# A change to a kernel

A Trainium2 kernel in Tile for eight cores. Each change is traced through the code before it is run; then its result is given, and at the end why.

## The inputs

From the reference program:

~~~python
kernel_name = 'mk_perceiver_d1_seqx_r4_887c45'
~~~

The reference program's inputs, by name, type and shape, before any split over the cores:

~~~text
x: bfloat16 [16, 64, 1024]
ctx_1024: bfloat16 [16, 1601, 256]
mask_SxS2_ff0: bfloat16 [64, 1601]
L0_attn_w_gate: bfloat16 [2752, 1024]
L0_attn_w_up: bfloat16 [2752, 1024]
L0_attn_w_down: bfloat16 [1024, 2752]
L0_ffn_router_w: bfloat16 [8, 1024]
L0_ffn_router_b: bfloat16 [8]
L0_ffn_A: bfloat16 [8, 16, 1024]
L0_ffn_Bm: bfloat16 [8, 1024, 16]
~~~

## The kernel

This version passes the check below.

~~~python
import contextlib
import math
from concourse import mybir
import concourse.bass as bass
from concourse.masks import make_identity
from concourse.libnrt import PhysicalAddress, get_dma_mask_from_physical, logical_to_physical_core_id
A = mybir.AluOpType
F = mybir.ActivationFunctionType
X = mybir.AxisListType.X
BF = mybir.dt.bfloat16
FP = mybir.dt.float32
ALL = [list(range(8))]
T = 1601
NC = 13
TP = NC * 128
I = 2752
NB = 22
KZ = 1376
CH = [(c * 512, min(512, I - c * 512)) for c in range(6)]
EPS = 1e-5
FORCE = False
def input_shard_spec():
    eight = ("core_a", "core_b", "hbm")
    return {
        "x": (eight, None, None),
        "ctx_1024": (eight, None, None),
        "L0_attn_w_gate": (None, eight),
        "L0_attn_w_up": (None, eight),
        "L0_attn_w_down": (eight, None),
    }
def kernel(tc, ins, outs):
    nc = tc.nc
    x_d = ins["x"].rearrange("b s d -> (b s) d")
    ctx_d = ins["ctx_1024"]
    mask_d = ins["mask_SxS2_ff0"][:, :]
    V, S_, G, P = nc.vector, nc.scalar, nc.gpsimd, nc.tensor
    outer = contextlib.ExitStack()
    order = contextlib.ExitStack()
    order.enter_context(tc.manual_schedule(engines={P.engine, S_.engine, V.engine}))
    keep = outer.enter_context(tc.sbuf_pool(name="keep", bufs=1))
    pmisc = outer.enter_context(tc.psum_pool(name="pmisc", bufs=2))
    wreg = outer.enter_context(tc.sbuf_pool(name="wreg", bufs=1))
    ident = keep.tile([128, 128], BF, name="ident")
    negh = keep.tile([128, 1], FP, name="negh")
    ones = keep.tile([128, 1], FP, name="ones")
    x_sb = keep.tile([128, 1024], BF, name="x_sb")
    x1 = keep.tile([128, 1024], FP, name="x1")
    wg = keep.tile([128, 8, I], BF, name="wg")
    t_wd = keep.tile([128, NB, 128], BF, name="t_wd")
    art = keep.tile([128, 8, 136], BF, name="art")
    bmt = keep.tile([128, 128, 8], BF, name="bmt")
    rb = keep.tile([1, 8], BF, name="rb")
    onesb = keep.tile([1, 128], BF, name="onesb")
    rall = keep.tile([128, 32], FP, name="rall")
    res = keep.tile([128, 2, 512], BF, name="res")
    bad = keep.tile([128, 4], FP, name="bad")
    badi = keep.tile([1, 1], mybir.dt.int32, name="badi")
    io = keep.tile([128, 8], FP, name="io")
    dum = keep.tile([128, 1], FP, name="dum")
    warm = keep.tile([128, 128], BF, name="warm")
    xn = keep.tile([128, 1024], BF, name="xn")
    xt = keep.tile([128, 8, 128], BF, name="xt")
    nb = keep.tile([128, 1], FP, name="nb")
    def half():
        return pmisc.tile([128, 1024], BF, name="half", tag="misc")
    def keep_warm(out, n):
        for _ in range(n):
            P.transpose(out[:, 0:128], warm[:], warm[:])
    def stats_done(pool, st, scale, tag):
        mv = pool.tile([128, 2], FP, name="mv" + tag)
        V.bn_aggr(mv[:], st[:])
        ve = pool.tile([128, 1], FP, name="ve" + tag)
        k = 1.0 / (scale * scale)
        V.tensor_scalar(ve[:], mv[:, 1:2], k, EPS * k, op0=A.mult, op1=A.add)
        rs = pool.tile([128, 1], FP, name="rs" + tag)
        G.tensor_tensor(rs[:], ve[:], negh[:], A.pow)
        return mv[:, 0:1], rs[:]
    def q_stats(pool, tag):
        st = pool.tile([128, 2, 6], FP, name="st" + tag)
        for h in range(2):
            V.bn_stats(st[:, h, :], x_sb[:, h * 512:(h + 1) * 512])
        return stats_done(pool, st, 1.0 / math.sqrt(32.0), tag)
    def q_cols(q, mr, c0, c1):
        V.tensor_scalar(q[:, c0:c1], x_sb[:, c0:c1], mr[0], mr[1], op0=A.subtract, op1=A.mult)
    def m_zero(m):
        for par in range(2):
            for b in range(2):
                r0 = par * 64 + b * 32
                V.memset(m[r0:r0 + 32, par::2, (1 - b) * 256:(2 - b) * 256], 0.0)
    def m_ident(m, groups, copy):
        for g in groups:
            o0 = (1 - g % 2) * 64
            copy(m[o0:o0 + 64, g, :].rearrange("p (k s) -> p k s", k=8),
                 ident[o0:o0 + 64, o0:o0 + 64].unsqueeze(1).to_broadcast([64, 8, 64]))
    def m_part(m, mi, q, qp, g, engs):
        par = g % 2
        for b in range(2):
            r0 = par * 64 + b * 32
            for r in range(4):
                h = g * 4 + r
                P.transpose(qp[r0:r0 + 32, r * 64:(r + 1) * 64], q[b * 64:(b + 1) * 64, h * 32:(h + 1) * 32],
                            ident[b * 64:(b + 1) * 64, b * 64:(b + 1) * 64])
        for b in range(2):
            r0 = par * 64 + b * 32
            engs[b](m[r0:r0 + 32, mi, b * 256:(b + 1) * 256], qp[r0:r0 + 32, 0:256])
    def keys(s, si, c2, kp, c0, c1, evac):
        for c in range(c0, c1):
            kk = 128 if c < 12 else 65
            P.transpose(kp[:, (c - c0) * 128:(c - c0) * 128 + kk], c2[0:kk, c].rearrange("p g b d -> p (g b d)"), ident[0:kk, 0:kk])
        n1 = min(T, c1 * 128)
        for par in range(2):
            lo = par * 64
            evac[par](s[lo:lo + 64, 2 * si + par, c0 * 128:n1], kp[lo:lo + 64, 0:n1 - c0 * 128])
    vv = (V.tensor_copy, V.tensor_copy)
    vs = (V.tensor_copy, S_.copy)
    with contextlib.ExitStack() as es:
        att = es.enter_context(tc.sbuf_pool(name="att", bufs=1))
        twp = es.enter_context(tc.sbuf_pool(name="twp", bufs=2))
        ppool = es.enter_context(tc.sbuf_pool(name="pp", bufs=4))
        psc = es.enter_context(tc.psum_pool(name="psc", bufs=2))
        pav = es.enter_context(tc.psum_pool(name="pav", bufs=2))
        s_t = att.tile([128, 8, TP], BF, name="s_t")
        v_t = att.tile([128, NC, 8, 2, 33], BF, name="v_t")
        m_t = att.tile([128, 8, 512], BF, name="m_t")
        q = att.tile([128, 1024], BF, name="q")
        st1 = att.tile([128, 8, 6], FP, name="st1")
        c_t = wreg.tile([128, NC, 2, 256], BF, name="c_t", offset=0)
        c2s = [wreg.tile([128, NC, 2, 2, 32], BF, name="c2_%d" % k, offset=13312 + 3328 * k) for k in range(2)]
        c2s += [wreg.tile([128, NC, 2, 2, 32], BF, name="c2_%d" % k, offset=31232 + 3328 * (k - 2)) for k in range(2, 4)]
        wn_g = wreg.tile([128, NB, 128], BF, name="wn_g", offset=19968)
        wn_u = wreg.tile([128, NB, 128], BF, name="wn_u", offset=25600)
        wn_d = att.tile([128, I], BF, name="wn_d")
        an = att.tile([128, 1024], BF, name="an")
        bn = att.tile([128, 8, 8, 16], BF, name="bn")
        bn2 = att.tile([128, 8, 8, 16], BF, name="bn2")
        rn = att.tile([8, 1024], BF, name="rn")
        nc.sync.dma_start(out=x_sb[:, 0:512], in_=x_d[:, 0:512])
        nc.scalar.dma_start(out=x_sb[:, 512:1024], in_=x_d[:, 512:1024])
        V.memset(dum[:], 0.0)
        S_.activation(dum[:], dum[:], F.Exp)
        V.memset(warm[:], 0.0)
        keep_warm(half(), 36)
        G.memset(ident[:], 0.0)
        G.memset(s_t[:, :, T:TP], 0.0)
        def load_c(c0, c1):
            for b in range(2):
                nc.sync.dma_start(out=c_t[:, c0:c1, b, :],
                                  in_=ctx_d[b, c0 * 128:c1 * 128, :].rearrange("(c p) d -> p c d", p=128))
        load_c(0, 4)
        nc.sync.dma_start(out=s_t[64:128, 0, 0:T], in_=mask_d)
        load_c(4, 8)
        load_c(8, 12)
        nc.sync.dma_start(out=c_t[0:65, 12, :, :], in_=ctx_d[:, 1536:T, :].rearrange("b p d -> p b d"))
        nc.sync.dma_start(out=s_t[0:64, 1, 0:T], in_=mask_d)
        for w, name in ((wn_g, "L0_attn_w_gate"), (wn_u, "L0_attn_w_up")):
            nc.sync.dma_start(out=w[:, 0:21, :], in_=ins[name][0:2688, :].rearrange("(p j) h -> p j h", p=128))
            nc.sync.dma_start(out=w[0:64, 21, :], in_=ins[name][2688:I, :])
        nc.sync.dma_start(out=wn_d[:], in_=ins["L0_attn_w_down"][:, :])
        nc.sync.dma_start(out=an[:], in_=ins["L0_ffn_A"].rearrange("e r d -> (e r) d"))
        nc.sync.dma_start(out=rn[:], in_=ins["L0_ffn_router_w"][:, :])
        nc.sync.dma_start(out=bn[:].rearrange("p e c r -> p e (c r)"),
                          in_=ins["L0_ffn_Bm"].rearrange("e (p c) r -> p e (c r)", p=128))
        for g in range(2, 8):
            lo = (1 - g % 2) * 64
            nc.sync.dma_start(out=s_t[lo:lo + 64, g, 0:T], in_=mask_d)
        nc.sync.dma_start(out=rb[:], in_=ins["L0_ffn_router_b"][:].unsqueeze(0))
        make_identity(nc, ident[:], nomemset=True)
        G.memset(negh[:], -0.5)
        G.memset(ones[:], 1.0)
        G.memset(onesb[:], 1.0)
        G.iota(io[:], pattern=[[1, 8]], base=0, channel_multiplier=0, allow_small_or_imprecise_dtypes=True)
        G.memset(v_t[:, :, :, :, 32:33], 1.0)
        G.memset(t_wd[64:128, NB - 1, :], 0.0)
        m_zero(m_t)
        def values(g, c0, c1, copy):
            if c0 < 12:
                copy(v_t[:, c0:min(c1, 12), g, :, 0:32], c_t[:, c0:min(c1, 12), :, g * 32:(g + 1) * 32])
            if c1 == NC:
                copy(v_t[0:65, 12, g, :, 0:32], c_t[0:65, 12, :, g * 32:(g + 1) * 32])
        def regroup(pr, c0, c1, copy):
            c2 = c2s[pr]
            for b in range(2):
                src = c_t[:, :, b, pr * 64:(pr + 1) * 64].rearrange("p c (g d) -> p c g d", g=2)
                if c0 < 12:
                    copy(c2[:, c0:min(c1, 12), :, b, :], src[:, c0:min(c1, 12)])
                if c1 == NC:
                    copy(c2[0:65, 12, :, b, :], src[0:65, 12])
        def job_keys(pr, c0, c1):
            kp = half()
            keys(s_t, pr, c2s[pr], kp, c0, c1, vv)
        def job_m(g, engs=vv):
            qp = half()
            m_part(m_t, g, q, qp, g, engs)
        mr = q_stats(att, "1")
        m_ident(m_t, (0,), S_.copy)
        regroup(0, 0, 4, V.tensor_copy)
        q_cols(q, mr, 0, 128)
        kp = psc.tile([128, 2048], BF, name="kp", tag="sp")
        for c in range(4):
            P.transpose(kp[:, c * 128:(c + 1) * 128], c2s[0][:, c].rearrange("p g b d -> p (g b d)"), ident[:])
        V.tensor_copy(s_t[0:64, 0, 0:512], kp[0:64, 0:512])
        m_part(m_t, 0, q, half(), 0, vv)
        V.tensor_copy(s_t[64:128, 1, 0:512], kp[64:128, 0:512])
        gg = G.tensor_copy
        for c0, c1 in ((0, 4), (4, 8), (8, NC)):
            values(0, c0, c1, gg)
        m_ident(m_t, (1,), gg)
        regroup(1, 0, NC, gg)
        values(1, 0, NC, gg)
        m_ident(m_t, (2, 3), gg)
        values(2, 0, NC, gg)
        regroup(2, 0, NC, gg)
        values(3, 0, NC, gg)
        m_ident(m_t, (4, 5), gg)
        values(4, 0, NC, gg)
        regroup(3, 0, NC, gg)
        values(5, 0, NC, gg)
        m_ident(m_t, (6, 7), gg)
        values(6, 0, NC, gg)
        values(7, 0, NC, gg)
        gg(bn2[:], bn[:].rearrange("p e c r -> p c e r"))
        jobs = []
        def prep_gu(w, tw):
            for j0 in range(0, NB, 4):
                def job(j0=j0):
                    wp = half()
                    n = 0
                    for j in range(j0, min(j0 + 4, NB)):
                        kk = 128 if j < 21 else 64
                        P.transpose(wp[:, n:n + kk], w[0:kk, j, :], ident[0:kk, 0:kk])
                        n += kk
                    V.tensor_copy(tw[:, j0 * 128:j0 * 128 + n], wp[:, 0:n])
                jobs.append(job)
        def prep_d(w):
            for j0 in range(0, NB, 4):
                def job(j0=j0):
                    wp = half()
                    for n, j in enumerate(range(j0, min(j0 + 4, NB))):
                        src = w[:, j:2688:21] if j < 21 else w[:, 2688:I]
                        P.transpose(wp[0:(128 if j < 21 else 64), n * 128:(n + 1) * 128], src, ident[:])
                    j1 = min(j0 + 4, 21)
                    V.tensor_copy(t_wd[:, j0:j1, :], wp[:, 0:(j1 - j0) * 128].rearrange("p (j h) -> p j h", h=128))
                    if j0 + 4 > 21:
                        V.tensor_copy(t_wd[0:64, 21, :], wp[0:64, (21 - j0) * 128:(22 - j0) * 128])
                jobs.append(job)
        def gather(dst, src):
            with tc.collective(replica_groups=ALL, shared_outs=[dst[:]], sems=1) as cc:
                inc = cc.remote_dma_broadcast_einops(dst[:], src, remote_sem=cc.sems[0], repeat="R p f -> S p R f")
                cc.wait_inc(cc.sems[0], inc, acquire=[dst[:]])
        def expert_weights():
            ap, bp, rp = half(), half(), pav.tile([128, 1024], BF, name="rp", tag="av")
            for h in range(8):
                P.transpose(ap[:, h * 128:(h + 1) * 128], an[:, h * 128:(h + 1) * 128], ident[:])
            for c in range(8):
                P.transpose(bp[:, c * 128:(c + 1) * 128], bn2[:, c].rearrange("p e r -> p (e r)"), ident[:])
            for h in range(8):
                P.transpose(rp[:, h * 8:(h + 1) * 8], rn[:, h * 128:(h + 1) * 128], ident[0:8, 0:8])
            S_.copy(art[:, :, 0:128], ap[:].rearrange("p (h e) -> p h e", h=8))
            S_.copy(bmt[:], bp[:].rearrange("q (c p) -> q p c", c=8))
            S_.copy(art[:, :, 128:136], rp[:, 0:64].rearrange("p (h e) -> p h e", h=8))
            S_.activation(dum[:], dum[:], F.Silu)
            keep_warm(pav.tile([128, 1024], BF, name="wp", tag="av"), 28)
        tw_g = twp.tile([128, I], BF, name="tw_g", tag="tw")
        tw_u = twp.tile([128, I], BF, name="tw_u", tag="tw")
        wus = []
        def gather_u():
            wus.append(wreg.tile([128, 8, I], BF, name="wu", offset=0))
            gather(wus[0], tw_u[:])
        def pair_jobs(pr):
            jobs.append(lambda: job_m(2 * pr))
            jobs.append(lambda: job_m(2 * pr + 1))
            for c0, c1 in ((0, 4), (4, 8), (8, 11), (11, NC)):
                jobs.append(lambda c0=c0, c1=c1: job_keys(pr, c0, c1))
        def job_piece(c0, c1):
            regroup(0, c0, c1, V.tensor_copy)
            job_keys(0, c0, c1)
        def job_first():
            q_cols(q, mr, 128, 512)
            job_m(1)
            q_cols(q, mr, 512, 1024)
        jobs.append(lambda: job_piece(4, 8))
        jobs.append(lambda: job_piece(8, 12))
        jobs.append(lambda: job_piece(12, NC))
        jobs.append(job_first)
        pair_jobs(1)
        prep_gu(wn_g, tw_g)
        pair_jobs(2)
        jobs.insert(len(jobs) - 6, lambda: gather(wg, tw_g[:]))
        prep_gu(wn_u, tw_u)
        pair_jobs(3)
        jobs.append(gather_u)
        prep_d(wn_d)
        units = [(g, c) for g in range(8) for c in range(NC)]
        avs = {}
        def scores(u):
            sp = psc.tile([128, 2, 512], FP, name="sp", tag="sp")
            for k in range(2):
                g, c = units[u + k]
                P.matmul(sp[:, k, :], s_t[:, g, c * 128:(c + 1) * 128], m_t[:, g, :], start=True, stop=True)
            pt = ppool.tile([128, 2, 512], BF, name="pt")
            S_.activation(pt[:], sp[:], F.Exp)
            return pt
        def finish(g):
            av = avs.pop(g)
            rec = rall[:, g * 4:(g + 1) * 4]
            tmp = twp.tile([128, 4, 32], FP, name="tmp")
            V.reciprocal(rec, av[:, :, 32])
            for b in range(2):
                for k in range(2):
                    lo = k * 64
                    V.tensor_tensor(tmp[b * 64:b * 64 + 64].rearrange("p (a k) d -> p a k d", k=2)[:, :, k, :],
                                    av[lo:lo + 64, 2 * b:2 * b + 2, 0:32],
                                    rec[lo:lo + 64, 2 * b:2 * b + 2].unsqueeze(2).to_broadcast([64, 2, 32]), A.mult)
            V.tensor_tensor(x1[:, g * 128:(g + 1) * 128], tmp[:].rearrange("p r d -> p (r d)"),
                            x_sb[:, g * 128:(g + 1) * 128], A.add)
            V.bn_stats(st1[:, g, :], x1[:, g * 128:(g + 1) * 128])
        def apply_v(u, pt, k):
            g, c = units[u + k]
            if c == 0:
                avs[g] = pav.tile([128, 4, 33], FP, name="av", tag="av")
            kk = 128 if c < 12 else 65
            for i in range(4):
                P.matmul(avs[g][:, i, :], pt[0:kk, k, i * 128:(i + 1) * 128], v_t[0:kk, c, g, i // 2, :],
                         start=(c == 0 and i == 0), stop=(c == NC - 1 and i == 3))
            if c == NC - 1:
                finish(g)
            return c == NC - 1
        pend = []
        for u in range(0, len(units), 2):
            pt = scores(u)
            pend += [(u, pt, 0), (u, pt, 1)]
            last = False
            while len(pend) > 4:
                last = apply_v(*pend.pop(0)) or last
            if jobs and u > 0 and not last:
                jobs.pop(0)()
        while pend:
            apply_v(*pend.pop(0))
        assert not jobs
        expert_weights()
        wu = wus[0]
        mean2, rs2 = stats_done(keep, st1, 1.0, "2")
    wdp = outer.enter_context(tc.sbuf_pool(name="wdp", bufs=1))
    wd = wdp.tile([128, 8, NB * 128], BF, name="wd")
    gather(wd, t_wd[:].rearrange("p j h -> p (j h)"))
    def dense(mean, rs, exact, hook=None):
        es = contextlib.ExitStack()
        t = "e" if exact else "f"
        ffn = es.enter_context(tc.sbuf_pool(name="ffn" + t, bufs=1))
        pmm = es.enter_context(tc.psum_pool(name="pmm" + t, bufs=4))
        ptr = es.enter_context(tc.psum_pool(name="ptr" + t, bufs=2))
        def norm_t(src, mean, rs, second):
            if second is not V:
                V.scalar_tensor_tensor(nb[:], mean, -1.0, rs, op0=A.mult, op1=A.mult)
            V.tensor_scalar(xn[:, 0:512], src[:, 0:512], mean, rs, op0=A.subtract, op1=A.mult)
            if second is V:
                V.tensor_scalar(xn[:, 512:1024], src[:, 512:1024], mean, rs, op0=A.subtract, op1=A.mult)
            else:
                S_.activation(xn[:, 512:1024], src[:, 512:1024], F.Identity, bias=nb[:], scale=rs)
            for k, eng in ((0, V.tensor_copy), (1, V.tensor_copy if second is V else S_.copy)):
                tp = ptr.tile([128, 1024], BF, name="tp", tag="tp")
                for h in range(4):
                    P.transpose(tp[:, h * 128:(h + 1) * 128], xn[:, (4 * k + h) * 128:(4 * k + h + 1) * 128], ident[:])
                eng(xt[:, 4 * k:4 * k + 4, :], tp[:, 0:512].rearrange("p (h n) -> p h n", h=4))
        norm_t(x1, mean, rs, V)
        s = ffn.tile([128, I], BF, name="s")
        sT = ffn.tile([128, NB, 128], BF, name="sT")
        ab = ffn.tile([128, I], BF, name="ab")
        u_ = ffn.tile([128, I], BF, name="u_")
        junk = ffn.tile([128, I], BF, name="junk")
        acc = ffn.tile([128, 6], FP, name="acc")
        unit = ffn.tile([128, 1], FP, name="unit")
        mid = ffn.tile([128, 17], FP, name="mid")
        cnt = ffn.tile([128, 24], FP, name="cnt")
        dd = ffn.tile([128, 24], FP, name="dd")
        stp = ffn.tile([128, 16], FP, name="stp")
        lim = ffn.tile([128, 12], FP, name="lim")
        def count(n, at, col, start=0.0):
            V.tensor_scalar(junk[:, 0:n], ab[:, 0:n], at, start, op0=A.is_le, op1=A.add, accum_out=cnt[:, col:col + 1])
            return cnt[:, col:col + 1]
        def bisect(steps, n, k):
            for i, w in enumerate(steps):
                V.tensor_scalar(dd[:, i:i + 1], count(n, mid[:, i:i + 1], i), float(k), -0.5, op0=A.is_lt, op1=A.add)
                V.scalar_tensor_tensor(mid[:, i + 1:i + 2], dd[:, i:i + 1], stp[:, i:i + 1], mid[:, i:i + 1],
                                       op0=A.mult, op1=A.add)
            return mid[:, len(steps):len(steps) + 1]
        def search_start(n, start, steps):
            V.reduce_sum(unit[:], acc[:, 0:(n + 511) // 512], axis=X)
            V.tensor_scalar(unit[:], unit[:], 1.0 / n, None, op0=A.mult)
            V.tensor_scalar(mid[:, 0:1], unit[:], start, None, op0=A.mult)
            for i, w in enumerate(steps):
                G.tensor_scalar(stp[:, i:i + 1], unit[:], 2.0 * w, None, op0=A.mult)
        def secant(t, n, k):
            lo, hi, slope, inv = (lim[:, i:i + 1] for i in range(4, 8))
            V.scalar_tensor_tensor(lo, unit[:], -0.1, t, op0=A.mult, op1=A.add)
            V.scalar_tensor_tensor(hi, unit[:], 0.1, t, op0=A.mult, op1=A.add)
            cl = count(n, lo, 16)
            ch = count(n, hi, 17)
            V.tensor_scalar(dd[:, 17:18], cl, -1.0, float(k), op0=A.mult, op1=A.add)
            V.tensor_tensor(dd[:, 16:17], ch, cl, A.subtract)
            V.tensor_scalar(dd[:, 16:17], dd[:, 16:17], 1.0, 5.0, op0=A.max, op1=A.mult)
            V.reciprocal(inv, dd[:, 16:17])
            V.tensor_tensor(slope, inv, unit[:], A.mult)
            V.scalar_tensor_tensor(lim[:, 8:9], dd[:, 17:18], slope, lo, op0=A.mult, op1=A.add)
            V.tensor_scalar(inv, slope, -float(n) / I, None, op0=A.mult)
            return lim[:, 8:9], inv
        def newton(t, inv, i, damp):
            slope = inv
            if damp != 1.0:
                slope = lim[:, i - 8:i - 7]
                G.tensor_scalar(slope, inv, damp, None, op0=A.mult)
            V.scalar_tensor_tensor(lim[:, i:i + 1], count(I, t, i, -float(KZ)), slope, t, op0=A.mult, op1=A.add)
            return lim[:, i:i + 1]
        def project(w, c0, n):
            ps = pmm.tile([128, 512], FP, name="ps")
            for h in range(8):
                P.matmul(ps[:, 0:n], xt[:, h, :], w[:, h, c0:c0 + n], start=(h == 0), stop=(h == 7))
            return ps
        for k, (c0, n) in enumerate(CH):
            ps = project(wg, c0, n)
            S_.activation(s[:, c0:c0 + n], ps[:, 0:n], F.Silu)
            S_.activation(ab[:, c0:c0 + n], s[:, c0:c0 + n], F.Abs, accum_out=acc[:, k:k + 1])
            if not exact and k == 0:
                search_start(512, 0.8, (0.4, 0.2, 0.1))
                th = bisect((0.4, 0.2, 0.1), 512, 256)
            if not exact and k == 2:
                th, inv = secant(th, 1536, 768)
        if exact:
            search_start(I, 1.0, [0.5 ** k for k in range(1, 17)])
            th = bisect([0.5 ** k for k in range(1, 17)], I, KZ)
        else:
            for i, damp in ((9, 1.0), (10, 0.7), (11, 0.5)):
                th = newton(th, inv, i, damp)
        dps = []
        def down(q, j0):
            if j0 == 0:
                dps.append(pmm.tile([128, 512], FP, name="ps"))
            a, b = ((0, 4), (4, 6), (6, 8))[q]
            for j in range(j0, min(j0 + 4, NB)):
                kk = 128 if j < 21 else 64
                P.matmul(dps[q][:, 0:(b - a) * 128].rearrange("p (r h) -> p r h", r=b - a), sT[0:kk, j, :],
                         wd[0:kk, a:b, j * 128:(j + 1) * 128], start=(j == 0), stop=(j == NB - 1))
        def blocks(k):
            j0 = 4 * k
            tp = ptr.tile([128, 1024], BF, name="tp", tag="tp")
            j1 = min(j0 + 4, 21)
            for n, j in enumerate(range(j0, min(j0 + 4, NB))):
                kk = 128 if j < 21 else 64
                P.transpose(tp[0:kk, n * 128:(n + 1) * 128], u_[:, j * 128:j * 128 + kk], ident[:])
            S_.copy(sT[:, j0:j1, :], tp[:, 0:(j1 - j0) * 128].rearrange("p (j n) -> p j n", n=128))
            if j0 + 4 > 21:
                S_.copy(sT[0:64, 21, :], tp[0:64, (21 - j0) * 128:(22 - j0) * 128])
        def up(k):
            c0, n = CH[k]
            ps = project(wu, c0, n)
            if k < 3:
                S_.copy(u_[:, c0:c0 + n], ps[:, 0:n])
                G.tensor_tensor(u_[:, c0:c0 + n], u_[:, c0:c0 + n], s[:, c0:c0 + n], A.mult)
            return ps
        def select(k, ps):
            c0, n = CH[k]
            if k < 3:
                V.scalar_tensor_tensor(u_[:, c0:c0 + n], ab[:, c0:c0 + n], th, u_[:, c0:c0 + n], op0=A.is_gt, op1=A.mult)
            else:
                V.tensor_tensor(u_[:, c0:c0 + n], ps[:, 0:n], s[:, c0:c0 + n], A.mult)
        def mask(k):
            c0, n = CH[k]
            V.scalar_tensor_tensor(s[:, c0:c0 + n], ab[:, c0:c0 + n], th, s[:, c0:c0 + n], op0=A.is_gt, op1=A.mult)
        pss = [up(k) for k in range(4)]
        if hook:
            hook()
        select(0, None)
        mask(3)
        select(3, pss[3])
        select(1, None)
        blocks(0)
        pss.append(up(4))
        blocks(3)
        blocks(1)
        mask(4)
        mask(5)
        select(4, pss[4])
        select(2, None)
        pss.append(up(5))
        select(5, pss[5])
        blocks(2)
        down(0, 0)
        blocks(4)
        down(0, 4)
        blocks(5)
        for j0 in (8, 12, 16, 20):
            down(0, j0)
        st2 = ffn.tile([128, 4, 6], FP, name="st2")
        def residual(q):
            a, b = ((0, 512), (512, 768), (768, 1024))[q]
            V.tensor_tensor(x1[:, a:b], dps[q][:, 0:b - a], x1[:, a:b], A.add)
            for c in range(a, b, 256):
                V.bn_stats(st2[:, c // 256, :], x1[:, c:c + 256])
        if not exact:
            V.tensor_scalar(lim[:, 0:1], unit[:], 2.0 ** -7, None, op0=A.mult)
            V.scalar_tensor_tensor(lim[:, 2:3], th, 2.0 ** -6, lim[:, 0:1], op0=A.mult, op1=A.max)
            V.tensor_tensor(lim[:, 0:1], th, lim[:, 2:3], A.subtract)
            V.tensor_tensor(lim[:, 1:2], th, lim[:, 2:3], A.add)
            below, above = count(I, lim[:, 0:1], 18), count(I, lim[:, 1:2], 19)
            V.tensor_scalar(bad[:, 2:3], below, float(KZ), None, op0=A.is_lt)
            V.tensor_scalar(bad[:, 3:4], above, float(KZ), None, op0=A.is_ge)
            jk = ffn.tile([128, 32], FP, name="jk")
            V.tensor_scalar(jk[:], rall[:], 1e-30, None, op0=A.is_gt, op1=A.add, accum_out=bad[:, 0:1])
            V.tensor_scalar(jk[:], rall[:], 1e30, None, op0=A.is_lt, op1=A.add, accum_out=bad[:, 1:2])
            good = ffn.tile([128, 1], FP, name="good")
            V.reduce_sum(good[:], bad[:], axis=X)
            V.tensor_scalar(good[:], good[:], 65.5, None, op0=A.is_gt)
            fp = ptr.tile([128, 1], FP, name="fp", tag="tp")
            P.matmul(fp[0:1, :], good[:], ones[:], start=True, stop=True)
            V.tensor_copy(badi[:], fp[0:1, :])
        for q in (1, 2):
            for j0 in range(0, NB, 4):
                down(q, j0)
        for q in range(3):
            residual(q)
        keep_warm(half(), 34)
        norm_t(x1, *stats_done(ffn, st2, 1.0, "3"), S_)
        hp = pmm.tile([128, 512], FP, name="ps")
        for h in range(8):
            P.matmul(hp[:, 0:136], xt[:, h, :], art[:, h, :], start=(h == 0), stop=False)
        P.matmul(hp[:, 128:136], onesb[:], rb[:], start=False, stop=True)
        lg = hp[:, 128:136]
        keep_warm(half(), 24)
        top = ffn.tile([128, 8], FP, name="top")
        idx = ffn.tile([128, 8], mybir.dt.uint32, name="idx")
        idf = ffn.tile([128, 2], FP, name="idf")
        gt = ffn.tile([128, 2], FP, name="gt")
        we = ffn.tile([128, 4, 8], FP, name="we")
        V.max(top[:], lg)
        V.tensor_tensor(gt[:, 0:1], top[:, 0:1], top[:, 1:2], A.subtract)
        S_.activation(gt[:, 1:2], gt[:, 0:1], F.Tanh, scale=0.5)
        V.max_index(idx[:], top[:], lg)
        V.tensor_copy(idf[:], idx[:, 0:2])
        for k in range(2):
            V.tensor_scalar(we[:, k, :], io[:], idf[:, k:k + 1], 0.25, op0=A.is_equal, op1=A.mult)
        V.tensor_tensor(we[:, 2, :], we[:, 0, :], we[:, 1, :], A.subtract)
        V.tensor_tensor(we[:, 3, :], we[:, 0, :], we[:, 1, :], A.add)
        V.scalar_tensor_tensor(we[:, 0, :], we[:, 2, :], gt[:, 1:2], we[:, 3, :], op0=A.mult, op1=A.add)
        hw = ffn.tile([128, 8, 16], BF, name="hw")
        V.tensor_tensor(hw[:], hp[:, 0:128].rearrange("p (e r) -> p e r", e=8),
                        we[:, 0, :].unsqueeze(2).to_broadcast([128, 8, 16]), A.mult)
        tp = ptr.tile([128, 1024], BF, name="tp", tag="tp")
        P.transpose(tp[:, 0:128], hw[:].rearrange("p e r -> p (e r)"), ident[:])
        hwt = ffn.tile([128, 128], BF, name="hwt")
        V.tensor_copy(hwt[:], tp[:, 0:128])
        for h in range(2):
            op = pmm.tile([128, 512], FP, name="ps")
            P.matmul(op[:], hwt[:], bmt[:, h * 64:(h + 1) * 64, :].rearrange("q p c -> q (p c)"), start=True, stop=True)
            V.tensor_tensor(res[:, h, :], op[:], x1[:, h * 512:(h + 1) * 512], A.add)
        es.close()
    def attention_exact():
        es = contextlib.ExitStack()
        fa = es.enter_context(tc.sbuf_pool(name="fa", bufs=1))
        ps_ = es.enter_context(tc.psum_pool(name="fps", bufs=1))
        qe = fa.tile([128, 1024], BF, name="qe")
        q_cols(qe, q_stats(fa, "x"), 0, 1024)
        sp = fa.tile([128, 2, TP], BF, name="spe")
        vp = fa.tile([128, NC, 2, 2, 33], BF, name="vpe")
        c2 = fa.tile([128, NC, 2, 2, 32], BF, name="c2e")
        mp = fa.tile([128, 2, 512], BF, name="mpe")
        pr_ = fa.tile([128, TP], BF, name="pre")
        pT = fa.tile([128, NC, 128], BF, name="pTe")
        sm = fa.tile([128, 8], FP, name="sme")
        tm = fa.tile([128, 32], FP, name="tme")
        st = fa.tile([128, 8, 6], FP, name="ste")
        m_zero(mp)
        m_ident(mp, range(2), V.tensor_copy)
        V.memset(sp[:, :, T:TP], 0.0)
        V.memset(vp[:, :, :, :, 32:33], 1.0)
        V.memset(pr_[:, T:TP], 0.0)
        nc.sync.dma_start(out=sp[64:128, 0, 0:T], in_=mask_d)
        nc.sync.dma_start(out=sp[0:64, 1, 0:T], in_=mask_d)
        for pr in range(4):
            for b in range(2):
                for g in range(2):
                    col = pr * 64 + g * 32
                    nc.sync.dma_start(out=c2[:, 0:12, g, b, :],
                                      in_=ctx_d[b, 0:1536, col:col + 32].rearrange("(c p) d -> p c d", p=128))
                    nc.sync.dma_start(out=c2[0:65, 12, g, b, :], in_=ctx_d[b, 1536:T, col:col + 32])
            for g in range(2):
                V.tensor_copy(vp[:, 0:12, g, :, 0:32], c2[:, 0:12, g])
                V.tensor_copy(vp[0:65, 12, g, :, 0:32], c2[0:65, 12, g])
            kp = ps_.tile([128, 2048], BF, name="kpe", tag="big")
            keys(sp, 0, c2, kp, 0, NC, vv)
            for g in range(2):
                m_part(mp, g, qe, half(), 2 * pr + g, vv)
            for g in range(2):
                for i in range(4):
                    sc = ps_.tile([128, 4, 512], FP, name="sce", tag="sc")
                    for k in range(4):
                        n = min(512, T - k * 512)
                        P.matmul(sc[:, k, 0:n], mp[:, g, i * 128:(i + 1) * 128], sp[:, g, k * 512:k * 512 + n],
                                 start=True, stop=True)
                        V.reduce_max(sm[:, k:k + 1], sc[:, k, 0:n], axis=X)
                    V.reduce_max(sm[:, 4:5], sm[:, 0:4], axis=X)
                    V.tensor_scalar(sm[:, 5:6], sm[:, 4:5], -1.0, None, op0=A.mult)
                    for k in range(4):
                        n = min(512, T - k * 512)
                        S_.activation(pr_[:, k * 512:k * 512 + n], sc[:, k, 0:n], F.Exp, bias=sm[:, 5:6])
                    for c0, c1 in ((0, 4), (4, 8), (8, 12), (12, NC)):
                        tp = half()
                        for c in range(c0, c1):
                            P.transpose(tp[:, (c - c0) * 128:(c - c0 + 1) * 128], pr_[:, c * 128:(c + 1) * 128], ident[:])
                        V.tensor_copy(pT[:, c0:c1, :], tp[:, 0:(c1 - c0) * 128].rearrange("p (c n) -> p c n", n=128))
                    av = pmisc.tile([128, 33], FP, name="ave", tag="misc")
                    b = i // 2
                    for c in range(NC):
                        kk = 128 if c < 12 else 65
                        P.matmul(av[:], pT[0:kk, c, :], vp[0:kk, c, g, b, :], start=(c == 0), stop=(c == NC - 1))
                    V.reciprocal(sm[:, 6:7], av[:, 32:33])
                    for k in range(2):
                        lo, bo = k * 64, b * 64
                        col = ((2 * pr + g) * 4 + (i % 2) * 2 + k) * 32
                        V.tensor_scalar(tm[bo:bo + 64, :], av[lo:lo + 64, 0:32], sm[lo:lo + 64, 6:7], None, op0=A.mult)
                        V.tensor_tensor(x1[bo:bo + 64, col:col + 32], tm[bo:bo + 64, :], x_sb[bo:bo + 64, col:col + 32], A.add)
        for g in range(8):
            V.bn_stats(st[:, g, :], x1[:, g * 128:(g + 1) * 128])
        out = stats_done(keep, st, 1.0, "y")
        es.close()
        return out
    every = tc.dram_tile([2, 8, 128, 512], BF, name="every")
    o_d = outs[0].rearrange("(r b) s d -> (b s) r d", r=8)
    for h in range(2):
        nc.sync.dma_start(out=every[h].rearrange("r p f -> p r f"),
                          in_=wg[:, h, 0:512].unsqueeze(1).to_broadcast([128, 8, 512]))
    coll = tc.collective(replica_groups=ALL, shared_outs=[every[:]], sems=2)
    ccs = []
    dense(mean2, rs2, False, lambda: ccs.append(coll.__enter__()))
    cc = ccs[0]
    order.close()
    if FORCE:
        V.memset(badi[:], 0)
    ok = nc.values_load(badi[0:1, 0:1], min_val=0, max_val=128)
    with tc.If(ok < 128, preferred_fallthrough_block=False):
        dense(*attention_exact(), True)
    for arm in tc.SwitchCoreId([mybir.EngineType.Pool], n=128):
        me = arm.logical % 8
        chip = [logical_to_physical_core_id(arm.logical - me + r) for r in range(8)]
        to = PhysicalAddress.from_phys(chip[0])
        masks = [get_dma_mask_from_physical(chip[r], chip[0]) for r in range(8)]
        if not me:
            cc.wait_entry_barrier(synchronizes=[])
        for h in range(2):
            if me:
                cc.remote_dma(every[h, me], res[:, h], remote_sem=cc.sems[h], pid=to.pnc, routing_id=to.rid,
                              dma_engine_mask=masks[me])
            else:
                cc.wait_inc(cc.sems[h], sum(bin(m).count("1") for m in masks[1:]), acquire=[every[h]])
    coll.__exit__(None, None, None)
    for h in range(2):
        nc.sync.dma_start(out=o_d[:, 0, h * 512:(h + 1) * 512], in_=res[:, h])
    for h in range(2):
        (nc.sync, nc.scalar)[h].dma_start(out=o_d[:, 1:8, h * 512:(h + 1) * 512], in_=every[h, 1:8].rearrange("r p f -> p r f"))
    outer.close()
~~~

## The check

Each version is built for the chip and then run in the instruction-level simulator with its race detector on. The run must end, and the outputs must be finite and agree with the reference within bounds. A version can fail by a data race, a semaphore race, a deadlock, NaN or inf, wrong values, a read of memory that it has not written, or a refusal by the build. The simulator fills memory that was never written with NaN and refuses most reads of bytes that still belong to an earlier tile. Tile gives a tile its slot at its first write; tiles of one tag take their slots in the order in which the code first writes them, while other ready work may be reordered; a deadlock over slots is found when the kernel is built. The race detector takes semaphore waits and drains, with what follows from them, as order. Queue order serves between TensorE's matmuls and transposes, except in the row-tile case below; on another engine it does not order a compute instruction's write after an earlier compute instruction's read, whatever the distance. It also counts as data races, when nothing orders them, two engines on one PSUM bank and 32-partition quadrant, reads included; two matmuls from different row tiles of one tiling mode into one bank and quadrant; and two Pool instructions in which different Q7 cores both read or both write the same 16 partitions, the cores being counted from each operand's start partition. A wait on an engine's compute instruction covers its earlier compute instructions. Most reads of SBUF or PSUM bytes last written under another tensor's name are refused, padding included.

## Change 1, to the kernel above

~~~diff
--- before.py
+++ after.py
@@ -53,6 +53,7 @@
     onesb = keep.tile([1, 128], BF, name="onesb")
     rall = keep.tile([128, 32], FP, name="rall")
     res = keep.tile([128, 2, 512], BF, name="res")
+    every = keep.tile([128, 2, 8, 512], BF, name="every")
     bad = keep.tile([128, 4], FP, name="bad")
     badi = keep.tile([1, 1], mybir.dt.int32, name="badi")
     io = keep.tile([128, 8], FP, name="io")
@@ -219,6 +220,7 @@
         values(6, 0, NC, gg)
         values(7, 0, NC, gg)
         gg(bn2[:], bn[:].rearrange("p e c r -> p c e r"))
+        G.memset(every[:], 0.0)
         jobs = []
         def prep_gu(w, tw):
             for j0 in range(0, NB, 4):
@@ -623,11 +625,7 @@
         out = stats_done(keep, st, 1.0, "y")
         es.close()
         return out
-    every = tc.dram_tile([2, 8, 128, 512], BF, name="every")
     o_d = outs[0].rearrange("(r b) s d -> (b s) r d", r=8)
-    for h in range(2):
-        nc.sync.dma_start(out=every[h].rearrange("r p f -> p r f"),
-                          in_=wg[:, h, 0:512].unsqueeze(1).to_broadcast([128, 8, 512]))
     coll = tc.collective(replica_groups=ALL, shared_outs=[every[:]], sems=2)
     ccs = []
     dense(mean2, rs2, False, lambda: ccs.append(coll.__enter__()))
@@ -647,13 +645,13 @@
             cc.wait_entry_barrier(synchronizes=[])
         for h in range(2):
             if me:
-                cc.remote_dma(every[h, me], res[:, h], remote_sem=cc.sems[h], pid=to.pnc, routing_id=to.rid,
+                cc.remote_dma(every[:, h, me], res[:, h], remote_sem=cc.sems[h], pid=to.pnc, routing_id=to.rid,
                               dma_engine_mask=masks[me])
             else:
-                cc.wait_inc(cc.sems[h], sum(bin(m).count("1") for m in masks[1:]), acquire=[every[h]])
+                cc.wait_inc(cc.sems[h], sum(bin(m).count("1") for m in masks[1:]), acquire=[every[:, h]])
     coll.__exit__(None, None, None)
     for h in range(2):
         nc.sync.dma_start(out=o_d[:, 0, h * 512:(h + 1) * 512], in_=res[:, h])
     for h in range(2):
-        (nc.sync, nc.scalar)[h].dma_start(out=o_d[:, 1:8, h * 512:(h + 1) * 512], in_=every[h, 1:8].rearrange("r p f -> p r f"))
+        (nc.sync, nc.scalar)[h].dma_start(out=o_d[:, 1:8, h * 512:(h + 1) * 512], in_=every[:, h, 1:8])
     outer.close()
~~~

### Trace

1. The hunks, in order.
- Hunk 1 adds `every` to `keep`: `[128, 2, 8, 512]` BF, 2·8·512·2 = 16384 bytes a partition.
- Hunk 2 adds `G.memset(every[:], 0.0)` after the `bn2` copy.
- Hunk 3 removes the DRAM tile `every` and the two sync DMAs that filled it from `wg`.
- Hunk 4 changes the index order in `remote_dma` and in `acquire`.
- Hunk 5 changes the final store's source to `every[:, h, 1:8]`.
- PSUM, pool tags and semaphore counts are untouched.

2. Space: does SBUF still hold everything? Growth is large, so it is added up, each tile rounded up to 32 bytes.
- `keep`: ident 256, negh and ones 64, x_sb 2048, x1 4096, wg 44032, t_wd 5632, art 2176, bmt 2048, rb 32, onesb 256, rall 128, res 2048, every 16384, bad/badi/io/dum 128, warm 256, xn 2048, xt 2048, nb 32, and mv/ve/rs for tags 2 and y 192. Total 83904.
- `wreg`: `wu` at offset 0 is the largest, 44032. Running total 127936.
- `att`: s_t 26624, v_t 13728, m_t 8192, q 2048, st1 192, wn_d 5504, an/bn/bn2/rn 8192, statistics 160. Total 64640.
- `twp`: 2·5504 + 2·512 = 12032. `pp`: 4·2048 = 8192.
- Attention phase: 127936 + 64640 + 12032 + 8192 = 212800.

3. The Trainium skill's SBUF page gives 224 KiB active less 16 KiB of descriptor scratch, about 208 KiB, which is 212992 bytes. The sum leaves 192 bytes. Correction to step 2: `q_stats(att, "1")` also names its tile `st1`, so the two may share one tag and slot, saving 64 bytes. The sum fits, but any small constants of the builder also live there, and they are not printed. This stays an open risk of refusal.

4. Later phases. `wd` is 45056. The `ffn` pool has s, ab, u_ and junk at 5504 each, sT at 5632, and under 2 KiB of small tiles, so about 29 KiB. That is about 74 KB against the 84864 bytes that attention used. `attention_exact` runs after the first `dense` has closed `ffn`, and its `fa` needs about 25 KB beside `wd`. Neither is the peak.

5. The new memset: is it legal and ordered? Pool writes SBUF, which is allowed, with zeros over all 128 partitions. Nothing else writes `every` locally. Its neighbour `gg(bn2[:], ...)` touches other tiles. Each Q7 core writes its own 16 partitions, so no two cores share a group within it. Closed.

6. Who writes the bytes before a remote write or a read? The memset writes all 8192 elements under the name `every`. `shared_outs=[every[:]]` hands the tile to the collective, entered by the hook after `pss = [up(k) for k in range(4)]`, so the memset is a tracked earlier writer. Could a peer's write land before core 0's memset? Core 0 offers the tile through the collective's entry, and `wait_entry_barrier` stays where it was. The inside of the entry is not printed.

7. Remote writes by hand. Core 1 writes `every[:, 0, 1]`, then `every[:, 1, 1]`; core 4 `every[:, h, 4]`; core 7 `every[:, h, 7]`. Source `res[:, h]` is `[128, 512]` and the destination is `[128, 512]`, 1024 contiguous bytes a partition with the partition in dim 0. For h = 1, me = 7 the last element is 4096 + 7·512 + 511 = 8191, in bounds. Slices are disjoint. An SBUF target is no new kind: `gather(wg, ...)` also delivers into an SBUF tile with `shared_outs=[dst[:]]`.

8. Semaphores. `cc.sems[h]` is waited for the sum of bits in `masks[1:]`, and each sender still uses `masks[me]`. Does the target memory change that count? The mask is unchanged, so the count stands. One semaphore per half; the wait takes the full sum, so no partial count is trusted. Closed.

9. The final store. `every[:, h, 1:8]` is `[128, 7, 512]`; `o_d[:, 1:8, h*512:(h+1)*512]` is `[128, 7, 512]`. Partition goes to row and r to r, as the old rearrangement gave. On core 0 slots 1–7 hold peers' results, ordered by `acquire=[every[:, h]]`. On cores 1–7 they hold the memset's zeros, finite and written. Slot 0 is never stored; `res` is.

10. The removed DMAs read `wg[:, h, 0:512]`. No explicit wait names them and no later line needs their copy. DRAM `every` has no remaining user. Closed.

11. Weighing. No certain fault appears. The chief risk is the build refusing for space with a margin of 192 to 256 bytes; next is the unseen entry ordering. The riskiest access is the remote write to `every[:, h, me]`, closed by `shared_outs=[every[:]]` and the `acquire` wait. The forecast is that the version passes.

Verdict before the run: it passes the check (chance of passing: 68 in 100).

### Result

The version passed the check.

## Why change 1 passed

A near version read memory that it had not written, or went out of bounds:

~~~text
concourse.bass_interp.WorkerFailure: Worker process crashed during simulation: 5 (exit code 1), 8 (exit code 1)
Worker 5 raised RuntimeError: Attempt to read data for sbuf tensor every_118 (id: 19) accessed memory that's uninitialized
(The other workers' errors are in this exception's `raised`, and on stderr.)
~~~

From that version to this one:

~~~diff
--- before.py
+++ after.py
@@ -221,4 +221,5 @@
         values(7, 0, NC, gg)
         gg(bn2[:], bn[:].rearrange("p e c r -> p c e r"))
+        G.memset(every[:], 0.0)
         jobs = []
         def prep_gu(w, tw):
~~~

The weak spot is the final store. Every core runs it and reads `every[:, h, 1:8]`, but the `if me:` arm sends `remote_dma` only towards `chip[0]`, so only core 0 receives peers' results. On cores 1–7 no remote write fills those slots. The line that keeps this right is `G.memset(every[:], 0.0)`: it writes all 2·8·512 = 8192 elements a partition under that name, so those cores store zeros.

The near version differs by that line alone. Its message lists workers 5 and 8 as crashed and prints worker 5's error alone: a read of uninitialized memory in SBUF tensor `every_118`. It does not name the instruction, but the final store is the only line of the kernel that reads `every`, and on core 0 the peers fill the slots that it reads. In the kernel before the change, the two sync DMAs from `wg[:, h, 0:512]` filled the DRAM tile instead.

On core 0, `cc.wait_inc` only declares the count. It holds nothing itself: `acquire=[every[:, h]]` makes the later store wait for the full sum, here the largest over the arms since the store follows the join. The rule that decides, from the stated check and the message, is that the SBUF bytes a DMA store reads must be written before it reads them. SBUF also held the 16384 bytes added.

The trace in hindsight. The forecast was right. Step 9 decided it: peers' results fill slots 1–7 on core 0, and the memset's zeros stand there on cores 1–7. Step 1 is false in its count: "Hunk 5 changes the final store's source", but the diff has four hunks, and the store stands in the fourth with the `remote_dma` lines. The space sum, with step 3's saving of 64 bytes, recounts to 212736 against about 208 KiB, a small margin, and the pass shows that the build accepted it. Step 6 rested on the collective's unprinted entry for peers' writes after the memset; no fault was reported there in this run. Step 11 named the remote write as the riskiest access, while the near version failed on a read of unwritten bytes.

To carry over. When a receive buffer is remade and its old fill removed, check that every core that reads the buffer has written those bytes, including cores to which no peer sends.
